# A change to a kernel

A Trainium2 kernel in raw Bass. Each change is traced through the code before it is run; then its result is given, and at the end why.

## The inputs

From the reference program:

~~~python
kernel_name = 'mk_early_fusion_d1_tok_img1024_r4_4a9458'
~~~

The reference program's inputs, by name, type and shape:

~~~text
x: float32 [64, 3, 64, 64]
txt: float32 [64, 128, 256]
L0_tok_W: float32 [256, 768]
L0_tok_b: float32 [256]
L0_tok_pos_emb: float32 [16, 256]
L0_attn_qkv_w: float32 [768, 256]
L0_attn_qkv_b: float32 [768]
L0_attn_fc_w: float32 [256, 256]
L0_attn_fc_b: float32 [256]
L0_ffn_w_ln1: float32 [256]
L0_ffn_Wq: float32 [256, 1024]
L0_ffn_Wkva: float32 [256, 64]
L0_ffn_Wkvb: float32 [32, 512]
L0_ffn_Wo: float32 [1024, 256]
L0_ffn_w_ln2: float32 [256]
L0_ffn_Wgate: float32 [256, 8]
L0_ffn_expert_bias: float32 [8]
L0_ffn_Wg: float32 [8, 256, 128]
L0_ffn_Wu: float32 [8, 256, 128]
L0_ffn_Wd: float32 [8, 128, 256]
L0_ffn_sWg: float32 [1, 256, 128]
L0_ffn_sWu: float32 [1, 256, 128]
L0_ffn_sWd: float32 [1, 128, 256]
~~~

## The kernel

This version passes the check below. Parts that the changes do not touch are left out, as marked.

~~~python
from contextlib import ExitStack
import numpy as np
import concourse.bass as bass
from concourse import mybir
F32 = mybir.dt.float32
F32R = mybir.dt.float32r
BF16 = mybir.dt.bfloat16
ALU = mybir.AluOpType
ACT = mybir.ActivationFunctionType
AX = mybir.AxisListType
P = 128
SEQS, IMG_TOK, TXT_TOK, D = 64, 16, 128, 256
T = IMG_TOK + TXT_TOK
DT = D // P
HEADS, GROUPS, HPG = 16, 4, 4
Q = 32
REM = T - P
PAD_T = P + Q
HD1 = D // HEADS
SPLIT = 6
# ... lines 21 to 25 left out
EXPERTS, ALL_E, TOPK, INNER = 8, 9, 2, 128
NEG = -1.0e30
CHUNK = 512
def need(engine, semaphore, value):
    if isinstance(value, int) and value <= 0:
        return
    engine.wait_ge(semaphore, value)
# ... lines 33 to 49 left out
def embed_phase(nc, dram, embedded, seqs):
# ... lines 51 to 53 left out
    with ExitStack() as ctx:
        sb = lambda name, shape, dt=F32: ctx.enter_context(nc.sbuf_tensor(name, shape, dt))
# ... lines 56 to 61 left out
        with nc.Block() as block:
# ... lines 63 to 82 left out
            def _(dve):
                n = width // IMG_TOK
                for c in range(chunks):
                    dve.wait_ge(sem["product"], c + 1)
                    for t in range(DT):
                        last = dve.scalar_tensor_tensor(
# ... lines 89 to 91 left out
                    last.then_inc(sem["embedded"], 1)
def attn1_phase(nc, dram, embedded, h1_scratch, seqs):
    with ExitStack() as ctx:
        sb = lambda name, shape, dt=F32: ctx.enter_context(nc.sbuf_tensor(name, shape, dt))
# ... lines 96 to 106 left out
        onehot_f = sb("a_onehot_f", [40, HEADS, P])
        onehot_rem_f = sb("a_onehot_rem_f", [41, HEADS, Q])
        onehot = sb("a_onehot", [40, HEADS, P], BF16)
        onehot_rem = sb("a_onehot_rem", [41, HEADS, Q], BF16)
# ... lines 111 to 126 left out
        stacks = [sb(f"a_stacks{i}", [SPLIT * HD1, 2 * HEADS * T + Q - REM], BF16) for i in range(2)]
        spill = [nc.dram_tensor(f"a_spill{i}", [PARTS, P, GROUPS * T], BF16).ap() for i in range(2)]
        v_main = [sb(f"a_v{i}", [P, HEADS, Q]) for i in range(2)]
        v_rem = [sb(f"a_vrem{i}", [P, GROUPS, P]) for i in range(2)]
        nmax = sb("a_nmax", [P, HEADS + GROUPS])
        nmax_parts = sb("a_nmax_parts", [P, 2, HEADS + GROUPS], BF16)
# ... lines 133 to 141 left out
        ps = ctx.enter_context(nc.psum_tensor("a_psum", [P, 8, 512], F32))
        sem = names(ctx, nc, "a", "weights const xload xs mean xc sq sqs var lnv rstd xn xnr res q qk c1 r1 c2 c3 spill0 spill1 spill2 stack "
                    "v vout vr vrout s max nm1 nm2 nmt nt st exp pv ou z lnz rz ot fc h1 store")
        EV = sem
        heads = range(HPG)
        def stacked(p, which, h, a, b):
            at = ((h % HPG * 2 + which) * GROUPS + h // HPG) * T
            return stacks[p][:, at + a:at + b]
# ... lines 150 to 163 left out
        def stack(sp, n, q):
            row, plane, src = GROUPS * T, P * GROUPS * T, spill[q]
            def write(part, made):
                if part == 0:
                    need_all(sp, (EV[made], 2 * n + 2), (EV["stack"], 16 * STACKS * (n - 1)))
# ... lines 169 to 171 left out
            def read(slot, a, b):
                dst = stacks[q][slot * HD1:(slot + 1) * HD1, 0:2 * HEADS * T].rearrange("d (j w c) -> d j w c", w=2, j=HPG)
                if a == b:
                    sp.dma_start(dst.rearrange("d j w c -> d (j w) c"),
                                 bass.AP(tensor=src.tensor, offset=src.offset + a * plane,
                                         ap=[[row, HD1], [HD1 * row, 2 * HPG], [1, row]])).then_inc(EV["stack"], 16)
                else:
                    for w, part in enumerate((a, b)):
                        sp.dma_start(dst[:, :, w, :],
                                     bass.AP(tensor=src.tensor, offset=src.offset + part * plane + w * HD1 * row,
                                             ap=[[row, HD1], [Q * row, HPG], [1, row]])).then_inc(EV["stack"], 16)
            write(0, "c1")
            write(1, "c2")
            need_all(sp, (EV["spill0"], 16 * (n + 1)), (EV["st"], GROUPS * (n - 1)))
# ... lines 186 to 227 left out
        def scores(pe, s, p, g):
            if g == 0:
                pe.wait_ge(EV["stack"], 16 * STACKS * (s + 1))
# ... lines 231 to 240 left out
            for j in heads:
                h = HPG * g + j
                mm = pe.matmul(b[Q * j:Q * j + Q, 0, 2 * T:3 * T], stacked(p, 0, h, P, PAD_T), stacked(p, 1, h, 0, T),
# ... lines 244 to 250 left out
        def scores_t(pe, s, p, g, v_read=None):
# ... lines 252 to 256 left out
            if g == 1:
                pe.wait_ge(EV["vout"], v_read)
# ... lines 259 to 265 left out
            for j in heads:
                h = HPG * g + j
                o = b[Q * j:Q * j + Q, 0, 2 * T:3 * T]
                pe.matmul(o, stacked(p, 1, h, P, PAD_T), stacked(p, 0, h, 0, T), start=True, stop=False)
                mm = pe.matmul(o, onehot_rem[:, h, :], nt[:, j, :], start=False, stop=True)
            mm.then_inc(EV["st"], 1)
        def weigh(pe, s, p, g):
# ... lines 273 to 281 left out
            for j in heads:
                mm = pe.matmul(b[Q * j:Q * j + Q], v_main[p][:, HPG * g + j, :], prob[g % 2][:, j, :],
# ... lines 284 to 292 left out
        def centre(dve, n, q):
            dve.wait_ge(EV["mean"], n + 1)
            dve.tensor_tensor(xc[:], x[q][:], spread(ps[:, 7, 0:T], 1, DT), ALU.subtract).then_inc(EV["xc"], 1)
# ... lines 296 to 305 left out
        def v_out(dve, n, q):
            dve.wait_ge(EV["v"], n + 1)
            dve.tensor_tensor(v_main[q][:, :, 0:HD1], ps[:, 4, 0:D].rearrange("p (h d) -> p h d", d=HD1),
                              bv[:].rearrange("p (h d) -> p h d", d=HD1), ALU.add).then_inc(EV["vout"], 1)
        def v_rem_out(dve, n, q):
            dve.wait_ge(EV["vr"], n + 1)
            for j in heads:
                r = slice(Q * j, Q * j + Q)
                last = dve.scalar_tensor_tensor(
                    out=v_rem[q][r, :, Q * j:Q * j + HD1],
# ... lines 316 to 319 left out
            last.then_inc(EV["vrout"], 1)
        def maxima(dve, s, g):
# ... lines 322 to 325 left out
            dve.tensor_reduce(nmax[:, HEADS + g:HEADS + g + 1], b[:, 0, 2 * T:3 * T], AX.X, ALU.max,
                              negate=True).then_inc(EV["max"], 1)
        def split_max(dve, s):
# ... lines 329 to 331 left out
            dve.tensor_tensor(nmax_parts[:, 1, :], nmax[:], nmax_parts[:, 0, :], ALU.subtract).then_inc(EV["nm2"], 1)
# ... lines 333 to 337 left out
        def sums(dve, s, g):
# ... lines 339 to 341 left out
            dve.stream_shuffle(z[:, g, :], ou[:, g, :], [HD1 + i % HD1 for i in range(Q)]).then_inc(EV["z"], 1)
        def residual(dve, s, p):
# ... lines 344 to 346 left out
            for t in range(DT):
                last = dve.scalar_tensor_tensor(out=h1[p][:, t, :], in0=ps[:, 6, t * T:(t + 1) * T],
                                                scalar=fcb[:, t:t + 1], in1=res[p][:, t, :], op0=ALU.add, op1=ALU.add)
            last.then_inc(EV["h1"], 1)
# ... lines 351 to 358 left out
        def repeat_last(act, n):
            act.wait_ge(EV["xn"], n + 1)
            act.activation(xn_rem[:].rearrange("p t (r j) -> p t r j", j=REM), spread(xn[:, :, P:T], 2, P // REM),
                           ACT.Copy).then_inc(EV["xnr"], 1)
        def first_part(act, n, which):
            act.wait_ge(EV["qk"], 2 * n + which + 1)
            need(act, EV["stack"], 16 * STACKS * n)
            act.activation(parts[0][:, which], qk[:, which], ACT.Copy).then_inc(EV["c1"], 1)
        def second_part(act, n, which):
            act.wait_ge(EV["r1"], 2 * n + which + 1)
            act.activation(parts[1][:, which], rest[:, which], ACT.Copy).then_inc(EV["c2"], 1)
        def max_rows(act, s):
            act.wait_ge(EV["nmt"], s + 1)
            act.activation(nt[0:40, :, 0:P], spread(ps[0:40, 7, 0:P], 1, HPG), ACT.Copy, scale=nt_rows[:, 0:1])
            act.activation(nt[0:40, :, P:T], ps[0:40, 7, 0:P].rearrange("p (j q) -> p j q", q=Q)[:, :, 0:REM],
                           ACT.Copy, scale=nt_rows[:, 1:2]).then_inc(EV["nt"], 1)
        def exps(act, s, g):
            act.wait_ge(EV["st"], GROUPS * s + g + 1)
# ... lines 377 to 396 left out
        def rest_one(pool, n, which):
            pool.wait_ge(EV["c1"], 2 * n + which + 1)
            pool.tensor_tensor(rest[:, which], qk[:, which], parts[0][:, which], ALU.subtract).then_inc(EV["r1"], 1)
        def third_part(pool, n, which):
            pool.wait_ge(EV["c2"], 2 * n + which + 1)
            pool.tensor_tensor(parts[2][:, which], rest[:, which], parts[1][:, which], ALU.subtract).then_inc(EV["c3"], 1)
# ... lines 403 to 416 left out
        with nc.Block() as block:
            @block.sync
            def _(sp):
# ... lines 420 to 424 left out
                stack(sp, 0, 0)
                def step(s, p, first, has_next, has_norm):
                    if has_norm:
                        load_x(sp, s + 2, p)
                    if has_next:
                        stack(sp, s + 1, 1 - p)
# ... lines 431 to 436 left out
            def _(pe):
# ... lines 438 to 447 left out
                def step(s, p, first, has_next, has_norm):
                    n, m = s + 1, s + 2
                    if has_next:
# ... lines 451 to 456 left out
                    if has_next:
                        project_v(pe, n)
                        project_v_rem(pe, n)
                    turn_max(pe, s, m if has_next else n)
# ... lines 461 to 465 left out
                    scores_t(pe, s, p, 1, m if has_next else n)
# ... lines 467 to 477 left out
            def _(dve):
# ... lines 479 to 483 left out
                for i in range(2):
                    dve.memset(stacks[i][:, 2 * HEADS * T:], 0.0)
                dve.memset(nt[Q:], 1.0)
                dve.memset(nt[0:Q], 0.0).then_inc(sem["const"], 1)
# ... lines 488 to 501 left out
                for i in range(2):
                    for j in heads:
                        r = slice(Q * j, Q * j + Q)
                        last = dve.tensor_copy(v_rem[i][r, :, Q * j + HD1:Q * j + Q],
                                               spread(spread(rem_mask[r, 0], 1, GROUPS), 2, HD1))
                last.then_inc(sem["const"], 1)
# ... lines 508 to 510 left out
                def step(s, p, first, has_next, has_norm):
# ... lines 512 to 514 left out
                    if has_next:
# ... lines 516 to 522 left out
                    if has_next:
# ... lines 524 to 539 left out
            def _(act):
# ... lines 541 to 551 left out
                def step(s, p, first, has_next, has_norm):
# ... lines 553 to 555 left out
                    if has_next:
# ... lines 557 to 574 left out
            def _(pool):
# ... lines 576 to 584 left out
                def step(s, p, first, has_next, has_norm):
# ... lines 586 to 590 left out
                    if has_next:
# ... lines 592 to 600 left out
def attn2_phase(nc, dram, h1_scratch, x2_scratch, seqs):
    with ExitStack() as ctx:
        sb = lambda name, shape, dt=F32: ctx.enter_context(nc.sbuf_tensor(name, shape, dt))
        RT = HPG + 1
# ... lines 605 to 609 left out
        wq_rope = sb("b_wq_rope", [P, DT, GROUPS, P])
        wkva = sb("b_wkva", [P, DT, P])
        w_ln = sb("b_w_ln", [P, DT])
        rope_cos = sb("b_rope_cos", [P, RT, T])
        rope_sin = sb("b_rope_sin", [P, RT, T])
        ones_avg = sb("b_ones_avg", [P, P])
        ones = sb("b_ones", [P, Q])
        eps = sb("b_eps", [P, 1])
        waited = sb("b_waited", [1, 1])
        masks_f = sb("b_masks_f", [P, 2 * P + T + REM])
        masks = sb("b_masks", [P, 2 * P + T + REM], BF16)
        mask_main, mask_main_t = masks[:, 0:P], masks[:, P:2 * P]
        mask_rem, mask_rem_t = masks[:, 2 * P:2 * P + T], masks[0:REM, 2 * P + T:]
        ident_f = sb("b_ident_f", [P, P])
        ident = sb("b_ident", [P, P], BF16)
        onehot_f = sb("b_onehot_f", [40, HEADS + GROUPS, P])
        onehot = sb("b_onehot", [40, HEADS + GROUPS, P], BF16)
        x = [sb(f"b_x{i}", [P, DT, T]) for i in range(2)]
        xs = sb("b_xs", [P, T])
        xc = sb("b_xc", [P, DT, T])
        sq = sb("b_sq", [P, DT, T])
        sqs = sb("b_sqs", [P, T])
        ln_var = sb("b_ln_var", [P, T])
        rstd = sb("b_rstd", [P, T])
        norm_a = sb("b_norm_a", [P, T])
        norm_b = sb("b_norm_b", [P, T])
        ln_rms = sb("b_ln_rms", [P, T])
        inv_rms = sb("b_inv_rms", [P, T])
# ... lines 638 to 652 stand in the diff
        nmax_parts = sb("b_nmax_parts", [P, 2, HEADS + GROUPS], BF16)
        nt = sb("b_nt", [40, P], BF16)
        prob = [sb(f"b_prob{i}", [P, HPG, P]) for i in range(2)]
        prob_q = sb("b_prob_q", [P, GROUPS, HPG, REM])
        prob_qq = sb("b_prob_qq", [REM, GROUPS, HPG, REM])
        ouz = sb("b_ouz", [P, 2, GROUPS, T])
        lnz = sb("b_lnz", [P, GROUPS, T])
        rz = sb("b_rz", [P, GROUPS, T])
        ot = sb("b_ot", [P, GROUPS, T])
# ... lines 662 to 674 stand in the diff
            token = n * T
            need_all(sp, (EV["xc"], n - 1), (EV["xload"], 16 * n))
            sp.dma_start(x[q][:], h1_scratch[:, :, bass.ds(token, T)]).then_inc(EV["xload"], 16)
        def stack(sp, n, q):
            for slot, (made, src) in enumerate((("qnh", nope[0]), ("rhi", roped_hi[q]), ("qnl", nope[1]), ("rlo", roped_lo[q]))):
                if slot == 0:
                    need_all(sp, (EV["expr_in"], n - 1), (EV["st"], GROUPS * (n - 1)), (EV[made], n + 1))
                else:
                    sp.wait_ge(EV[made], n + 1)
                for j in range(HPG):
                    sp.dma_start(stacks[q][Q * slot:Q * slot + Q, j * GROUPS * T:(j + 1) * GROUPS * T].bitcast(F32),
                                 src[Q * j:Q * j + Q, 0:GROUPS, :].rearrange("p g j -> p (g j)").bitcast(F32)).then_inc(EV["stack"], 16)
        def store_x2(sp, s, p):
            token = s * T
            need_all(sp, (EV["x2"], s + 1), (EV["store"], 16 * (s + 1)))
            sp.dma_start(x2_scratch[:, :, bass.ds(token, T)], x2[p][:]).then_inc(EV["store"], 16)
        def mean(pe, n):
            pe.wait_ge(EV["xs"], n + 1)
            need(pe, EV["nt"], n - 1)
            pe.matmul(ps[:, 6, 0:T], ones_avg[:], xs[:], start=True, stop=True).then_inc(EV["mean"], 1)
        def var(pe, n):
            pe.wait_ge(EV["sqs"], n + 1)
            pe.wait_ge(EV["xc"], n + 1)
            pe.matmul(ps[:, 6, 0:T], ones_avg[:], sqs[:], start=True, stop=True).then_inc(EV["var"], 1)
        def project_nope(pe, n):
            pe.wait_ge(EV["raw"], n + 1)
            for g in range(GROUPS):
                for k in range(DT):
                    mm = pe.matmul(ps[:, 4 + g // 2, (g % 2) * T:(g % 2 + 1) * T], wq_nope[:, k, g, :], xr[:, k, :],
                                   start=(k == 0), stop=(k == DT - 1))
            mm.then_inc(EV["qn"], 1)
        def project_rope(pe, n):
            pe.wait_ge(EV["xr"], n + 1)
            need(pe, EV["exp"], GROUPS * (n - 1))
            for g in range(RT):
                for k in range(DT):
                    w = wq_rope[:, k, g, :] if g < GROUPS else wkva[:, k, :]
                    mm = pe.matmul(ps[:, 4 + g // 3, (g % 3) * T:(g % 3 + 1) * T], w, xr[:, k, :],
                                   start=(k == 0), stop=(k == DT - 1))
            mm.then_inc(EV["qr"], 1)
        def project_v(pe, n):
            pe.wait_ge(EV["qnl"], n + 1)
            for k in range(DT):
                pe.matmul(ps[:, 4, 0:LAT], xr[:, k, 0:P], wkva[:, k, 0:LAT], start=(k == 0), stop=(k == DT - 1))
            for k in range(DT):
# ... lines 720 to 740 stand in the diff
            need(pe, EV["nb"], n_var)
            pe.matmul(ps[0:40, 6, 0:P], nmax_parts[:].rearrange("p a c -> p (a c)"), ident[:],
                      start=True, stop=True).then_inc(EV["nmt"], 1)
        def scores_t(pe, s, p, G, v_read=None):
            if G == 0:
                pe.wait_ge(EV["vout"], v_read)
            need(pe, EV["exp"], GROUPS * s + G - 1)
            b = ps[:, 4 + G % 2, :]
            q = places(p)[:, HPG * G:HPG * G + HPG, 0:P]
            pe.matmul(b, ident[:], spread(mask_main_t, 1, HPG), start=True, stop=False)
            pe.matmul(b, roped_hi[p][:, GROUPS, 0:P], q, start=False, stop=False)
            pe.matmul(b, roped_lo[p][:, GROUPS, 0:P], q, start=False, stop=False)
            if G == 0:
                pe.wait_ge(EV["nt"], s + 1)
            for m in members:
                mm = pe.matmul(b[:, m * P:(m + 1) * P], onehot[:, HPG * G + m, :], nt[:], start=False, stop=(m == HPG - 1))
            mm.then_inc(EV["st"], 1)
        def scores_t_rem(pe, s, p, n_var):
            pe.wait_ge(EV["nt"], s + 1)
            pe.wait_ge(EV["nb"], n_var)
            b, bb = ps[:, 6, 0:2 * P], ps[0:REM, 6, 2 * P:4 * P]
            q = places(p)[:, :, P:T]
            rem_max = nt[:].rearrange("r (m q) -> r m q", q=Q)[:, :, 0:REM]
            w = HPG * REM
            pe.matmul(b, roped_hi[p][:, GROUPS, 0:P], q, start=True, stop=False)
            pe.matmul(b, roped_lo[p][:, GROUPS, 0:P], q, start=False, stop=False)
            for G in range(GROUPS):
                pe.matmul(b[:, G * w:(G + 1) * w], onehot[:, HEADS + G, :], rem_max, start=False, stop=(G == GROUPS - 1))
            pe.matmul(bb, roped[p][:, GROUPS, P:T], q.bitcast(F32), start=True, stop=False)
            pe.matmul(bb, ident[0:REM, 0:REM], spread(mask_rem_t, 1, HEADS), start=False, stop=False)
            for G in range(GROUPS):
                mm = pe.matmul(bb[:, G * w:(G + 1) * w], onehot[:, HEADS + G, 0:REM], rem_max, start=False, stop=(G == GROUPS - 1))
            mm.then_inc(EV["expr_in"], 1)
        def weigh(pe, s, p, G):
            pe.wait_ge(EV["exp"], GROUPS * s + G + 1)
            for m in members:
                pe.matmul(ps[Q * m:Q * m + Q, G, 0:P], v_main[p][:], prob[G % 2][:, m, :], start=True, stop=True)
            for m in members:
                mm = pe.matmul(ps[Q * m:Q * m + Q, G, P:2 * P], ones[:], prob[G % 2][:, m, :], start=True, stop=True)
            mm.then_inc(EV["pv"], 1)
        def weigh_rem(pe, s, p):
            pe.wait_ge(EV["expr"], s + 1)
            need(pe, EV["x2"], s)
            for m in members:
                for i, (v, vr) in enumerate(((v_main[p][:], v_rem[p][:]), (ones[:], ones[0:REM, :]))):
                    o = ps[Q * m:Q * m + Q, 7, i * HPG * REM:(i + 1) * HPG * REM]
                    pe.matmul(o, v, prob_q[:, :, m, :], start=True, stop=False)
                    mm = pe.matmul(o, vr, prob_qq[:, :, m, :], start=False, stop=True)
            mm.then_inc(EV["pvr"], 1)
        def project_out(pe, s):
            pe.wait_ge(EV["ot"], s + 1)
            pe.wait_ge(EV["oz"], s + 1)
            for t in range(DT):
                for G in range(GROUPS):
                    mm = pe.matmul(ps[:, 7, t * T:(t + 1) * T], wo[:, G, t * P:(t + 1) * P], ot[:, G, :],
                                   start=(G == 0), stop=(G == GROUPS - 1))
            mm.then_inc(EV["wo"], 1)
        def centre(dve, n, q):
            dve.wait_ge(EV["mean"], n + 1)
            need(dve, EV["x1"], n)
            dve.tensor_tensor(xc[:], x[q][:], spread(ps[:, 6, 0:T], 1, DT), ALU.subtract).then_inc(EV["xc"], 1)
        def rms_terms(dve, n):
            dve.wait_ge(EV["rstd"], n + 1)
            dve.tensor_tensor(norm_a[:], rstd[:], ps[:, 6, 0:T], ALU.mult).then_inc(EV["na"], 1)
            dve.wait_ge(EV["na"], n + 1)
            dve.tensor_tensor(norm_b[:], norm_a[:], rstd[:], ALU.mult).then_inc(EV["nb"], 1)
        def rms_norm(dve, n):
            dve.wait_ge(EV["ir"], n + 1)
            dve.tensor_tensor(both[:], rstd[:], inv_rms[:], ALU.mult).then_inc(EV["both"], 1)
            dve.wait_ge(EV["both"], n + 1)
            need(dve, EV["v"], n)
            for t in range(DT):
                last = dve.scalar_tensor_tensor(out=xr[:, t, :], in0=xc[:, t, :], scalar=w_ln[:, t:t + 1], in1=both[:],
# ... lines 814 to 823 stand in the diff
            dve.memset(waited[:], 0.0)
            dve.stream_shuffle(swapped[:].rearrange("p a b -> p (a b)"), raw[:].rearrange("p a b -> p (a b)"),
                               [i ^ 1 for i in range(Q)]).then_inc(EV["swap"], 1)
            dve.wait_ge(EV["swap"], n + 1)
            dve.tensor_tensor(with_sin[:], swapped[:], rope_sin[:], ALU.mult).then_inc(EV["sin"], 1)
        def rotate(dve, n, q):
            dve.wait_ge(EV["sin"], n + 1)
            dve.wait_ge(EV["cos"], n + 1)
            dve.tensor_tensor(roped[q][:], with_sin[:], with_cos[:], ALU.add).then_inc(EV["rope"], 1)
        def v_out(dve, n, q):
            dve.wait_ge(EV["v"], n + 1)
            dve.tensor_copy(v_main[q][:], ps[:, 4, 0:LAT])
            dve.tensor_copy(v_rem[q][:], ps[0:REM, 4, LAT:2 * LAT]).then_inc(EV["vout"], 1)
        def maxima(dve, s, G):
            dve.wait_ge(EV["s"], GROUPS * s + G + 1)
            dve.tensor_reduce(nmax[:, HPG * G:HPG * G + HPG], ps[:, G % 2, :].rearrange("p (m k) -> p m k", m=HPG),
                              AX.X, ALU.max, negate=True)
            dve.tensor_reduce(nmax[:, HEADS + G:HEADS + G + 1], ps[:, 2 + G % 2, 0:T], AX.X, ALU.max,
                              negate=True).then_inc(EV["max"], 1)
        def split_max(dve, s):
            dve.wait_ge(EV["max"], GROUPS * (s + 1))
            dve.tensor_copy(nmax_parts[:, 0, :], nmax[:]).then_inc(EV["nm1"], 1)
            dve.wait_ge(EV["nm1"], s + 1)
            dve.tensor_tensor(nmax_parts[:, 1, :], nmax[:], nmax_parts[:, 0, :], ALU.subtract).then_inc(EV["nm2"], 1)
        def weighed_out(dve, s, G):
            dve.wait_ge(EV["pv"], GROUPS * s + G + 1)
            if G == 0:
                need(dve, EV["ot"], s)
            dve.tensor_copy(ouz[:, :, G, 0:P], ps[:, G, 0:2 * P].rearrange("p (a q) -> p a q", a=2)).then_inc(EV["ou"], 1)
        def weighed_rem_out(dve, s):
            dve.wait_ge(EV["pvr"], s + 1)
            w = HPG * REM
            for i in range(2):
                last = dve.tensor_copy(ouz[:, i, :, P:T], ps[:, 7, i * w:(i + 1) * w].rearrange("p (g q) -> p g q", q=REM))
            last.then_inc(EV["oz"], 1)
        def residual(dve, s, p):
            dve.wait_ge(EV["wo"], s + 1)
            need(dve, EV["store"], 16 * (s + 1))
            dve.wait_ge(EV["x1"], s + 1)
            dve.tensor_tensor(x2[p][:], ps[:, 7, 0:2 * T].rearrange("p (t j) -> p t j", t=DT), x1[p][:],
                              ALU.add).then_inc(EV["x2"], 1)
        def square(act, n):
            act.wait_ge(EV["xc"], n + 1)
            act.activation(sq[:], xc[:], ACT.Square).then_inc(EV["sq"], 1)
        def inv_std(act, n):
            act.wait_ge(EV["var"], n + 1)
            act.activation(ln_var[:], ps[:, 6, 0:T], ACT.Ln, bias=eps[:]).then_inc(EV["lnv"], 1)
            act.wait_ge(EV["lnv"], n + 1)
            act.activation(rstd[:], ln_var[:], ACT.Exp, scale=-0.5).then_inc(EV["rstd"], 1)
        def inv_mean_square(act, n):
            act.wait_ge(EV["nb"], n + 1)
            act.activation(ln_rms[:], norm_b[:], ACT.Ln, bias=eps[:]).then_inc(EV["lnr"], 1)
            act.wait_ge(EV["lnr"], n + 1)
            act.activation(inv_rms[:], ln_rms[:], ACT.Exp, scale=-0.5).then_inc(EV["ir"], 1)
        def nope_high(act, n):
# ... lines 879 to 893 stand in the diff
        def exps(act, s, G):
            act.wait_ge(EV["st"], GROUPS * s + G + 1)
            need(act, EV["pv"], GROUPS * s + G - 1)
            act.activation(prob[G % 2][:], ps[:, 4 + G % 2, :].rearrange("p (m q) -> p m q", m=HPG), ACT.Exp,
                           scale=0.125).then_inc(EV["exp"], 1)
        def exps_rem(act, s):
            act.wait_ge(EV["expr_in"], s + 1)
            act.activation(prob_q[:].rearrange("p a b q -> p (a b q)"), ps[:, 6, 0:2 * P], ACT.Exp, scale=0.125)
            act.activation(prob_qq[:].rearrange("p a b q -> p (a b q)"), ps[0:REM, 6, 2 * P:4 * P], ACT.Exp,
                           scale=0.125).then_inc(EV["expr"], 1)
        def inv_sums(act, s):
            act.wait_ge(EV["oz"], s + 1)
            act.activation(lnz[:], ouz[:, 1], ACT.Ln).then_inc(EV["lnz"], 1)
            act.wait_ge(EV["lnz"], s + 1)
            act.activation(rz[:], lnz[:], ACT.Exp, scale=-1.0).then_inc(EV["rz"], 1)
        def add_tiles(pool, n, q):
            pool.wait_ge(EV["xload"], 16 * (n + 1))
            need(pool, EV["mean"], n)
            pool.tensor_tensor(xs[:], x[q][:, 0, :], x[q][:, 1, :], ALU.add).then_inc(EV["xs"], 1)
        def add_squares(pool, n):
            pool.wait_ge(EV["sq"], n + 1)
            pool.tensor_tensor(sqs[:], sq[:, 0, :], sq[:, 1, :], ALU.add).then_inc(EV["sqs"], 1)
        def layer_norm(pool, n, q):
            pool.wait_ge(EV["rstd"], n + 1)
            need(pool, EV["x2"], n - 1)
            pool.tensor_tensor(x1[q][:], xc[:], spread(rstd[:], 1, DT), ALU.mult).then_inc(EV["x1"], 1)
        def times_cos(pool, n):
# ... lines 921 to 928 stand in the diff
                need(pool, EV["wo"], s)
            pool.tensor_tensor(ot[:], ouz[:, 0], rz[:], ALU.mult).then_inc(EV["ot"], 1)
        def each_step(engine, step):
            step(0, 0, True, True, True)
            if seqs > 4:
                with engine.Fori(0, (seqs - 4) // 2) as i:
                    step(i * 2 + 1, 1, False, True, True)
                    step(i * 2 + 2, 0, False, True, True)
            step(seqs - 3, 1, False, True, True)
            step(seqs - 2, 0, False, True, False)
            step(seqs - 1, 1, False, False, False)
        with nc.Block() as block:
            @block.sync
            def _(sp):
                for dst, name in ((wqn_t, "wqn_t"), (wkb_t, "wkb_t"), (wo_n, "wo_n"), (wq_rope, "wq_rope"), (wkva, "wkva"),
                                  (w_ln, "w_ln1"), (rope_cos, "rope_cos"), (rope_sin, "rope_sin"), (masks_f, "masks"),
                                  (ident_f, "ident"), (onehot_f, "onehot2")):
                    sp.dma_start(dst[:], dram[name]).then_inc(sem["weights"], 16)
                load_x(sp, 0, 0)
                load_x(sp, 1, 1)
                stack(sp, 0, 0)
                def step(s, p, first, has_next, has_norm):
                    if has_norm:
                        load_x(sp, s + 2, p)
                    if has_next:
                        stack(sp, s + 1, 1 - p)
                    if not first:
                        store_x2(sp, s - 1, 1 - p)
# ... lines 957 to 960 left out
            def _(pe):
                pe.wait_ge(sem["weights"], 176)
                for j in range(HPG):
                    for t in range(DT):
                        for g in range(GROUPS):
                            r = slice(Q * j, Q * j + Q)
                            pe.matmul(ps[:, j, (t * GROUPS + g) * LAT:(t * GROUPS + g + 1) * LAT],
                                      wqn_t[r, g, t * P:(t + 1) * P], wkb_t[r, g, :], start=True, stop=True)
                for j in range(HPG):
                    for g in range(GROUPS):
                        r = slice(Q * j, Q * j + Q)
                        mm = pe.matmul(ps[Q * g:Q * g + Q, 4 + j, 0:D], wkb_t[r, g, :], wo_n[r, g, :], start=True, stop=True)
# ... lines 973 to 982 left out
                def step(s, p, first, has_next, has_norm):
                    n, m = s + 1, s + 2
                    if has_next:
                        project_rope(pe, n)
                    scores(pe, s, p, 0)
                    if has_next:
                        project_nope(pe, n)
                    scores(pe, s, p, 1)
                    scores(pe, s, p, 2)
                    scores(pe, s, p, 3)
                    if has_next:
                        project_v(pe, n)
                    if not first:
                        project_out(pe, s - 1)
                    turn_max(pe, s, m if has_next else n)
                    scores_t(pe, s, p, 0, m if has_next else n)
                    if has_norm:
                        mean(pe, m)
                    scores_t(pe, s, p, 1)
                    weigh(pe, s, p, 0)
                    scores_t(pe, s, p, 2)
                    if has_norm:
                        var(pe, m)
                    weigh(pe, s, p, 1)
                    scores_t(pe, s, p, 3)
                    scores_t_rem(pe, s, p, s + 3 if has_norm else seqs)
                    weigh(pe, s, p, 2)
                    weigh(pe, s, p, 3)
                    weigh_rem(pe, s, p)
                each_step(pe, step)
                project_out(pe, seqs - 1)
            @block.vector
            def _(dve):
                dve.memset(ones_avg[:], 1.0 / D).then_inc(sem["const"], 1)
                dve.memset(ones[:], 1.0).then_inc(sem["const"], 1)
                dve.memset(eps[:], EPS)
                dve.memset(waited[:], 0.0).then_inc(sem["store"], 16)
                for i in range(2):
                    dve.memset(stacks[i][:, HEADS * T:].bitcast(F32), 0.0)
                dve.wait_ge(sem["weights"], 176)
                dve.tensor_copy(masks[:], masks_f[:]).then_inc(sem["const"], 1)
                dve.tensor_copy(ident[:], ident_f[:]).then_inc(sem["const"], 1)
                dve.tensor_copy(onehot[:], onehot_f[:]).then_inc(sem["const"], 2)
                dve.wait_ge(sem["absorb"], 1)
                for j in range(HPG):
                    last = dve.tensor_copy(wq_nope[:].rearrange("p t g (j r) -> p j (t g) r", j=HPG)[:, j],
                                           ps[:, j, 0:D].rearrange("p (a r) -> p a r", r=LAT))
                last.then_inc(sem["absorbed"], 1)
                dve.tensor_copy(wo[:], ps[:, 4:8, 0:D]).then_inc(sem["absorbed"], 1)
                centre(dve, 0, 0)
                rms_terms(dve, 0)
                rms_norm(dve, 0)
                turn(dve, 0)
                rotate(dve, 0, 0)
                nope_low(dve, 0)
                v_out(dve, 0, 0)
                centre(dve, 1, 1)
                rms_terms(dve, 1)
                rms_norm(dve, 1)
                def step(s, p, first, has_next, has_norm):
                    n, m = s + 1, s + 2
                    if has_next:
                        turn(dve, n)
                    maxima(dve, s, 0)
                    if has_next:
                        rotate(dve, n, 1 - p)
                        nope_low(dve, n)
                    maxima(dve, s, 1)
                    maxima(dve, s, 2)
                    maxima(dve, s, 3)
                    split_max(dve, s)
                    if has_next:
                        v_out(dve, n, 1 - p)
                    if not first:
                        residual(dve, s - 1, 1 - p)
                    if has_norm:
                        centre(dve, m, p)
                    weighed_out(dve, s, 0)
                    if has_norm:
                        rms_terms(dve, m)
                    weighed_out(dve, s, 1)
                    if has_norm:
                        rms_norm(dve, m)
                    weighed_out(dve, s, 2)
                    weighed_out(dve, s, 3)
                    weighed_rem_out(dve, s)
                each_step(dve, step)
                residual(dve, seqs - 1, 1)
            @block.scalar
            def _(act):
                act.preload_act_table_set("natural_log_exp_and_others")
                act.wait_ge(sem["const"], 6)
                square(act, 0)
                inv_std(act, 0)
                inv_mean_square(act, 0)
                rope_raw(act, 0)
                nope_high(act, 0)
                rope_high(act, 0, 0)
                square(act, 1)
                inv_std(act, 1)
# ... lines 1083 to 1092 stand in the diff
                    exps(act, s, 0)
                    if has_norm:
                        square(act, m)
                    exps(act, s, 1)
                    if has_norm:
                        inv_std(act, m)
                    exps(act, s, 2)
                    if has_norm:
                        inv_mean_square(act, m)
                    exps(act, s, 3)
                    exps_rem(act, s)
                each_step(act, step)
                inv_sums(act, seqs - 1)
            @block.gpsimd
            def _(pool):
                add_tiles(pool, 0, 0)
                add_squares(pool, 0)
                layer_norm(pool, 0, 0)
                times_cos(pool, 0)
                rope_low(pool, 0, 0)
                add_tiles(pool, 1, 1)
                add_squares(pool, 1)
                def step(s, p, first, has_next, has_norm):
                    n, m = s + 1, s + 2
                    if not first:
                        divide(pool, s - 1)
                    if has_norm:
                        add_tiles(pool, m, p)
                    if has_next:
# ... lines 1122 to 1128 left out
def moe_phase(nc, dram, h1_scratch, x2_scratch, out_dram, tokens, width):
    chunks = tokens // width
    tiles = width // P
    with ExitStack() as ctx:
        sb = lambda name, shape, dt=F32: ctx.enter_context(nc.sbuf_tensor(name, shape, dt))
# ... lines 1134 to 1170 left out
        misc = ctx.enter_context(nc.psum_tensor("m_misc", [P, 512], F32))
# ... lines 1172 to 1234 left out
        def normalise(dve, n, q):
# ... lines 1236 to 1238 left out
            for t in range(DT):
                last = dve.scalar_tensor_tensor(out=xn[:, t, :], in0=x2[q][:, t, :], scalar=w_ln[:, t:t + 1], in1=rstd[:],
                                                op0=ALU.mult, op1=ALU.mult)
            last.then_inc(sem["xn"], 1)
        def weights_low(dve, i):
            dve.wait_ge(sem["split_hi"], i + 1)
            dve.tensor_tensor(up_parts[1][:, i], raw_up[i % 2][:], up_parts[0][:, i].bitcast(F32), ALU.subtract)
            dve.tensor_tensor(down_parts[1][:, i], raw_down[i % 2][:], down_parts[0][:, i].bitcast(F32),
                              ALU.subtract).then_inc(sem["split_lo"], 1)
        def choose(dve, n):
# ... lines 1249 to 1252 left out
            at = misc[:, 0:tiles * EXPERTS].rearrange("p (i e) -> p i e", e=EXPERTS)
            dve.tensor_tensor(logit[:], at, spread(gate_bias[:], 1, tiles), ALU.add).then_inc(route, 1)
# ... lines 1255 to 1269 left out
            dve.tensor_tensor(diff[:], top2[:], top[:], ALU.subtract).then_inc(sem["diff"], 1)
# ... lines 1271 to 1277 left out
        def shares(dve, n):
# ... lines 1279 to 1294 left out
            dve.tensor_tensor(comb_parts[:, :, 1, :], comb[:], comb_parts[:, :, 0, :].bitcast(F32), ALU.subtract).then_inc(route, 1)
# ... lines 1296 to 1306 left out
        def finish(dve, c, p):
# ... lines 1308 to 1310 left out
            for t in range(DT):
                last = dve.tensor_tensor(out[p][:, t, :], y[t][:, 0:width], both[p][:, t, :], ALU.add)
            last.then_inc(sem["out"], 1)
# ... lines 1314 to 1321 left out
        def norm_high(act, n, q):
            act.wait_ge(sem["xn"], n + 1)
            need(act, sem["gu"], ALL_E * (n - 1))
            act.activation(xn_parts[q][0][:], xn[:], ACT.Copy).then_inc(sem["xnh"], 1)
        def weights_high(act, i):
            act.wait_ge(sem[f"raw{i % 2}"], 32 * (i // 2 + 1))
            act.activation(up_parts[0][:, i], raw_up[i % 2][:], ACT.Copy)
            act.activation(down_parts[0][:, i], raw_down[i % 2][:], ACT.Copy).then_inc(sem["split_hi"], 1)
# ... lines 1330 to 1332 left out
        def share_rows(act, n, q):
            act.wait_ge(sem["combT"], n + 1)
            need(act, sem["share"], EXPERTS * (n - 1))
            act.activation(comb_rows[q][:], misc[0:2 * EXPERTS, 0:width], ACT.Copy).then_inc(sem["rows"], 1)
# ... lines 1337 to 1340 left out
        def hidden_high(act, c, p, i):
# ... lines 1342 to 1344 left out
            act.activation(hidden_parts[b][0][:], hidden[b][:], ACT.Copy).then_inc(sem["hi"], 1)
# ... lines 1346 to 1348 left out
        def norm_low(pool, n, q):
            pool.wait_ge(sem["xnh"], n + 1)
            pool.tensor_tensor(xn_parts[q][1][:], xn[:], xn_parts[q][0][:].bitcast(F32), ALU.subtract).then_inc(sem["xnl"], 1)
# ... lines 1352 to 1354 left out
        def hidden_low(pool, c, p, i):
            b = (p + i) % 2
            pool.wait_ge(sem["hi"], ALL_E * c + i + 1)
            pool.tensor_tensor(hidden_parts[b][1][:], hidden[b][:], hidden_parts[b][0][:].bitcast(F32),
                               ALU.subtract).then_inc(sem["lo"], 1)
# ... lines 1360 to 1367 left out
        with nc.Block() as block:
            @block.sync
            def _(sp):
# ... lines 1371 to 1374 left out
                for i in places:
                    need(sp, sem["split_lo"], i - 1)
                    sp.dma_start(raw_up[i % 2][:], dram["up"][:, i]).then_inc(sem[f"raw{i % 2}"], 16)
                    sp.dma_start(raw_down[i % 2][:], dram["down"][:, i]).then_inc(sem[f"raw{i % 2}"], 16)
# ... lines 1379 to 1497 left out
def host_layouts(a):
# ... lines 1499 to 1511 left out
    w = a["L0_attn_qkv_w"].T.reshape(D, HEADS, 3, HD1)
    b = a["L0_attn_qkv_b"].reshape(HEADS, 3, HD1)
# ... lines 1514 to 1517 left out
    fcw = np.zeros((HPG, Q, GROUPS, D), np.float32)
# ... lines 1519 to 1532 left out
    up = np.stack([np.concatenate([a["L0_ffn_s" + w], a["L0_ffn_" + w]]) for w in ("Wg", "Wu")])
# ... lines 1534 to 1540 left out
    cos, sin = (np.repeat(c(angle).T, 2, 0).astype(np.float32) for c in (np.cos, np.sin))
    sin[0::2] *= -1
    cos_tiles, sin_tiles = np.ones((P, HPG + 1, T), np.float32), np.zeros((P, HPG + 1, T), np.float32)
    for quadrant in range(4):
        r = slice(Q * quadrant, Q * quadrant + Q)
        cos_tiles[r, :HPG], sin_tiles[r, :HPG] = cos[:, None], sin[:, None]
        if quadrant % 2:
            cos_tiles[r, HPG], sin_tiles[r, HPG] = cos, sin
    f["rope_cos"], f["rope_sin"] = cos_tiles, sin_tiles
    one, two = np.arange(P)[:, None], np.arange(P)[None, :]
    masks = np.zeros((P, 2 * P + T + REM), np.float32)
    masks[:, 0:P][two > one] = NEG
    masks[:, P:2 * P][one > two] = NEG
    last = np.where(one % Q < REM, P + one % Q, T)
    masks[:, 2 * P:2 * P + T][np.arange(T)[None, :] > last] = NEG
    masks[:REM, 2 * P + T:][one[:REM] > two[:, :REM]] = NEG
    f["masks"] = masks
    row, place = np.arange(2 * (HEADS + GROUPS))[:, None] % (HEADS + GROUPS), np.arange(HEADS + GROUPS)[None, :]
    f["onehot2"] = np.broadcast_to((row == place).astype(np.float32)[:, :, None], (40, HEADS + GROUPS, P))
    rows = np.arange(P)
    f["rem_mask"] = (rows % Q < REM).astype(np.float32)[:, None]
    f["ident"] = np.eye(P, dtype=np.float32)
    cols = np.arange(HEADS + GROUPS)
    owns = np.zeros((HEADS + GROUPS, HEADS), np.float32)
    for h in range(HEADS):
        owns[h, h] = owns[HEADS + h // HPG, h] = 1
    f["onehot1"] = np.broadcast_to(np.concatenate([owns, owns])[:, :, None], (40, HEADS, P))
    rem = np.zeros((41, HEADS, Q), np.float32)
    rem[:40, :, :REM] = np.concatenate([owns, owns])[:, :, None]
    rem[40, :, REM:] = NEG
    f["onehot1_rem"] = rem
    main = np.concatenate([cols < HEADS] * 2)
    f["nt_rows"] = np.stack([main, ~main], 1).astype(np.float32)
    return {k: np.ascontiguousarray(v) for k, v in f.items()}
def build(nc, dram, out, seqs):
    h1 = nc.dram_tensor("h1_scratch", [P, DT, seqs * T], F32).ap()
    x2 = nc.dram_tensor("x2_scratch", [P, DT, seqs * T], F32).ap()
# ... lines 1578 to 1594 left out
~~~

## The check

Each version is built for the chip and then run in the instruction-level simulator with its race detector on. The run must end, and the outputs must be finite and agree with the reference within bounds. A version can fail by a data race, a semaphore race, a deadlock, NaN or inf, wrong values, a read of memory that it has not written, or a refusal by the build. The simulator fills memory that was never written with NaN and refuses most reads of bytes that still belong to an earlier tile.

## Change 1, to the kernel above

~~~diff
--- before.py
+++ after.py
@@ -638,15 +638,19 @@
         both = sb("b_both", [P, T])
         x1 = [sb(f"b_x1{i}", [P, DT, T]) for i in range(2)]
         xr = sb("b_xr", [P, DT, T])
+        nope_b = sb("b_nope_b", [P, GROUPS, T], BF16)
         nope = [sb(f"b_nope{i}", [P, GROUPS, T], F32R) for i in range(2)]
         raw = sb("b_raw", [P, RT, T])
         swapped = sb("b_swapped", [P, RT, T])
         with_cos = sb("b_with_cos", [P, RT, T])
         with_sin = sb("b_with_sin", [P, RT, T])
         roped = [sb(f"b_roped{i}", [P, RT, T]) for i in range(2)]
+        roped_b = [sb(f"b_roped_b{i}", [P, RT, T], BF16) for i in range(2)]
+        keys_b = [sb(f"b_keys_b{i}", [P, T], BF16) for i in range(2)]
         roped_hi = [sb(f"b_roped_hi{i}", [P, RT, T], F32R) for i in range(2)]
         roped_lo = [sb(f"b_roped_lo{i}", [P, RT, T], F32R) for i in range(2)]
         stacks = [sb(f"b_stacks{i}", [P, HEADS * T + Q - REM], F32R) for i in range(2)]
+        stack_b = sb("b_stack_b", [P, GROUPS, HPG * T + Q - REM], BF16)
         v_main = [sb(f"b_v{i}", [P, LAT]) for i in range(2)]
         v_rem = [sb(f"b_vrem{i}", [REM, LAT]) for i in range(2)]
         nmax = sb("b_nmax", [P, HEADS + GROUPS])
@@ -662,13 +666,12 @@
         x2 = [sb(f"b_x2{i}", [P, DT, T]) for i in range(2)]
         ps = ctx.enter_context(nc.psum_tensor("b_psum", [P, 8, 512], F32))
         sem = names(ctx, nc, "b", "weights const absorb absorbed xload xs mean xc sq sqs var lnv rstd na nb lnr ir both x1 xr "
-                    "qn qr qnh qnl raw cos swap sin rope rhi rlo stack v vout "
+                    "qn qr qnh qnl raw cos swap sin rope rope_b rhi rlo kb stack cast nope_b v vout "
                     "s max nm1 nm2 nmt nt st exp expr_in expr pv pvr ou oz lnz rz ot wo x2 store")
         EV = sem
         members = range(HPG)
-        def place(p, G, m, a, b):
-            at = (HPG * G + m) * T
-            return stacks[p][:, at + a:at + b]
+        def place_b(G, m, a, b):
+            return stack_b[:, G, m * T + a:m * T + b]
         def places(p):
             return stacks[p][:, 0:HEADS * T].rearrange("p (h j) -> p h j", j=T)
         def load_x(sp, n, q):
@@ -720,21 +723,25 @@
                 mm = pe.matmul(ps[0:REM, 4, LAT:2 * LAT], xr[:, k, P:T], wkva[:, k, 0:LAT], start=(k == 0), stop=(k == DT - 1))
             mm.then_inc(EV["v"], 1)
         def scores(pe, s, p, G):
+            pe.wait_ge(EV["cast"], GROUPS * s + G + 1)
             if G == 0:
-                pe.wait_ge(EV["stack"], 16 * 16 * (s + 1))
+                pe.wait_ge(EV["kb"], s + 1)
                 need(pe, EV["ou"], GROUPS * s - 1)
             elif G == 1:
                 need(pe, EV["ou"], GROUPS * s)
             else:
                 need(pe, EV["max"], GROUPS * s + G - 1)
             b, br = ps[:, G % 2, :], ps[:, 2 + G % 2, 0:T]
-            keys = roped[p][:, GROUPS, :]
+            keys = roped_b[p][:, GROUPS, :], keys_b[p][:]
             pe.matmul(b, ident[:], spread(mask_main, 1, HPG), start=True, stop=False)
             for m in members:
-                pe.matmul(b[:, m * P:(m + 1) * P], place(p, G, m, 0, P).bitcast(F32), keys[:, 0:P], start=False, stop=(m == HPG - 1))
+                for i in range(2):
+                    pe.matmul(b[:, m * P:(m + 1) * P], place_b(G, m, 0, P), keys[i][:, 0:P], start=False,
+                              stop=(m == HPG - 1 and i == 1))
             pe.matmul(br, ident[:], mask_rem, start=True, stop=False)
             for m in members:
-                mm = pe.matmul(br[Q * m:Q * m + Q], place(p, G, m, P, PAD_T).bitcast(F32), keys, start=False, stop=True)
+                for i in range(2):
+                    mm = pe.matmul(br[Q * m:Q * m + Q], place_b(G, m, P, PAD_T), keys[i], start=False, stop=(i == 1))
             mm.then_inc(EV["s"], 1)
         def turn_max(pe, s, n_var):
             pe.wait_ge(EV["nm2"], s + 1)
@@ -814,10 +821,11 @@
                                                 op0=ALU.mult, op1=ALU.mult)
             last.then_inc(EV["xr"], 1)
         def nope_low(dve, n):
-            dve.wait_ge(EV["qnh"], n + 1)
+            dve.wait_ge(EV["nope_b"], n + 1)
+            dve.tensor_copy(nope[0][:], nope_b[:]).then_inc(EV["qnh"], 1)
             for c in range(2):
                 last = dve.tensor_tensor(nope[1][:, 2 * c:2 * c + 2, :], ps[:, 4 + c, 0:2 * T].rearrange("p (g j) -> p g j", g=2),
-                                         nope[0][:, 2 * c:2 * c + 2, :].bitcast(F32), ALU.subtract)
+                                         nope_b[:, 2 * c:2 * c + 2, :], ALU.subtract)
             last.then_inc(EV["qnl"], 1)
         def turn(dve, n):
             dve.wait_ge(EV["raw"], n + 1)
@@ -879,15 +887,23 @@
             act.wait_ge(EV["qn"], n + 1)
             need(act, EV["stack"], 16 * 16 * n)
             for c in range(2):
-                last = act.activation(nope[0][:, 2 * c:2 * c + 2, :], ps[:, 4 + c, 0:2 * T].rearrange("p (g j) -> p g j", g=2), ACT.Copy)
-            last.then_inc(EV["qnh"], 1)
+                last = act.activation(nope_b[:, 2 * c:2 * c + 2, :], ps[:, 4 + c, 0:2 * T].rearrange("p (g j) -> p g j", g=2), ACT.Copy)
+            last.then_inc(EV["nope_b"], 1)
         def rope_raw(act, n):
             act.wait_ge(EV["qr"], n + 1)
             act.activation(raw[:, 0:3, :], ps[:, 4, 0:3 * T].rearrange("p (g j) -> p g j", g=3), ACT.Copy)
             act.activation(raw[:, 3:5, :], ps[:, 5, 0:2 * T].rearrange("p (g j) -> p g j", g=2), ACT.Copy).then_inc(EV["raw"], 1)
         def rope_high(act, n, q):
             act.wait_ge(EV["rope"], n + 1)
-            act.activation(roped_hi[q][:], roped[q][:], ACT.Copy).then_inc(EV["rhi"], 1)
+            act.activation(roped_b[q][:], roped[q][:], ACT.Copy).then_inc(EV["rope_b"], 1)
+            act.wait_ge(EV["rope_b"], n + 1)
+            act.activation(roped_hi[q][:], roped_b[q][:], ACT.Copy).then_inc(EV["rhi"], 1)
+        def cast(act, s, p, G):
+            if G == 0:
+                act.wait_ge(EV["stack"], 16 * 16 * (s + 1))
+                need(act, EV["s"], GROUPS * s)
+            c = slice(G * HPG * T, (G + 1) * HPG * T + Q - REM)
+            act.activation(stack_b[:, G], stacks[p][:, c].bitcast(F32), ACT.Copy).then_inc(EV["cast"], 1)
         def max_rows(act, s):
             act.wait_ge(EV["nmt"], s + 1)
             act.activation(nt[:], ps[0:40, 6, 0:P], ACT.Copy).then_inc(EV["nt"], 1)
@@ -921,8 +937,10 @@
             pool.wait_ge(EV["raw"], n + 1)
             pool.tensor_tensor(with_cos[:], raw[:], rope_cos[:], ALU.mult).then_inc(EV["cos"], 1)
         def rope_low(pool, n, q):
-            pool.wait_ge(EV["rhi"], n + 1)
-            pool.tensor_tensor(roped_lo[q][:], roped[q][:], roped_hi[q][:].bitcast(F32), ALU.subtract).then_inc(EV["rlo"], 1)
+            pool.wait_ge(EV["rope_b"], n + 1)
+            need(pool, EV["st"], GROUPS * (n - 1))
+            pool.tensor_tensor(roped_lo[q][:], roped[q][:], roped_b[q][:], ALU.subtract).then_inc(EV["rlo"], 1)
+            pool.tensor_tensor(keys_b[q][:], roped[q][:, GROUPS, :], roped_b[q][:, GROUPS, :], ALU.subtract).then_inc(EV["kb"], 1)
         def divide(pool, s):
             pool.wait_ge(EV["rz"], s + 1)
             if isinstance(s, int):
@@ -1083,10 +1101,15 @@
                 inv_mean_square(act, 1)
                 def step(s, p, first, has_next, has_norm):
                     n, m = s + 1, s + 2
+                    cast(act, s, p, 0)
+                    cast(act, s, p, 1)
                     if not first:
                         inv_sums(act, s - 1)
                     if has_next:
                         rope_raw(act, n)
+                    cast(act, s, p, 2)
+                    cast(act, s, p, 3)
+                    if has_next:
                         nope_high(act, n)
                         rope_high(act, n, 1 - p)
                     max_rows(act, s)
~~~

### Trace

1. The hunks, in order.
   - New SBUF: `nope_b` [P,4,144] BF16, `roped_b` x2 [P,5,144] BF16, `keys_b` x2 [P,144] BF16, `stack_b` [P,4,592] BF16.
   - New semaphores `rope_b`, `kb`, `cast`, `nope_b`. `place` becomes `place_b`.
   - `scores` waits `cast` and `kb` instead of `stack`, and multiplies bf16 stationary slices by two bf16 key parts into banks G%2 and 2+G%2.
   - `nope_low` (DVE) now also writes `nope[0]` and increments `qnh`.
   - `nope_high` writes `nope_b`. `rope_high` writes `roped_b`, then `roped_hi`. A new ACT `cast` copies `stacks[p]` into `stack_b`.
   - `rope_low` (Pool) waits `rope_b`, subtracts `roped_b`, and also writes `keys_b`.
   - The ACT step gains four casts.

2. Space and names. The growth is 1152+2880+576+4736 = 9344 bytes per partition. The printed attn2 tensors, plus the absorb weights as their uses imply, come to about 133 KB. The Trainium skill's SBUF page gives about 208 KiB usable, so the growth is far from the limit. Semaphores go from 54 to 58, under the 256 on the core, of which some are reserved.

3. Do the `stack_b` indices stay inside? `HPG*T + Q - REM` = 576+16 = 592. `place_b(G, 3, P, PAD_T)` covers 432+128 to 432+160 = 592, which is the end. `cast` for G=0 reads 0..592, for G=1 576..1168, and for G=3 1728..2320. The last equals the width `HEADS*T + Q - REM` = 2304+16. Both sides have 592 elements.

4. Is every byte that `cast` reads written? The 16 DMAs of `stack` cover four slots of 32 rows and four blocks of 576 columns, hence columns 0..2304 on all 128 partitions. Columns 2304..2320 come from `dve.memset(stacks[i][:, HEADS * T:]...)`. ACT waits `const` 6, the total of 1+1+1+1+2, whose last increment is on a later DVE instruction. For G<3 the 16 extra columns are the next head's, finite data for unused score rows, and the mask matmul gives every row its values.

5. Does `cast` overwrite `stack_b` under a reader? For s=0 the need is zero. For s=1, G=0 waits `s` >= 4, the end of `scores(0,3)`. For s=5 it waits 20, all groups of s=4. Casts 1 to 3 sit behind that wait on ACT. The last, s=seqs-1, waits 4(seqs-1). `scores(s,G)` waits `cast` >= 4s+G+1, so at s=5, G=2 it needs 23, exactly that cast. Both directions are ordered.

6. `stacks[q]` has a new reader, ACT. `stack(n)` slot 0 waits `st` >= 4(n-1), meaning every `scores_t` of n-2. PE issued those after waiting for the four casts of n-2, so the casts are finished. `scores_t` reads `places(p)` with no `stack` wait of its own on PE; the chain is `stack` >= 256(s+1), ACT, `cast`, PE. The same chain carries `rhi` and `rlo` for `roped_hi[p]` and `roped_lo[p]`.

7. Can the `stack` wait be met by a mixture of two rounds? Before, `qnh` followed ACT's `need(act, EV["stack"], 256*n)`. Now `qnh` comes from DVE after `nope_b` >= n+1, and that increment still follows the ACT wait. For n=1, no DMA of round 1 starts before `stack` reaches 256. The shared-semaphore hazard of the Trainium skill's DMA page does not open.

8. `nope_b` is single. `nope_high(n)` writes after `stack` >= 256n; those DMAs followed `qnl` >= n, the last DVE read of `nope_b` for n-1. `nope[0]` and `nope[1]` are rewritten by DVE after `nope_b` n+1, so the DMA reads of n-1 are over. Banks 4 and 5 are read by ACT, then by DVE after `nope_b`; `project_v` waits `qnl`. No two engines meet in a bank there.

9. `roped_b[q]` for n=s+1 is rewritten while n-2=s-1 may be in use? ACT has already passed `cast(s,0)` with `s` >= 4s, so `scores(s-1)` has read it. Pool's last read at n-2 is the `keys_b` subtraction with `kb`, which PE waited for before those scores. `roped_hi[q]` is reread by PE until `scores_t_rem(n-2)`: `rope` n+1 follows `raw`, which follows `qr`, from matmuls issued after step s-1. The skill's TensorE page states that matmuls complete in program order, so this holds.

10. `rope_low` lost the `rhi` wait. It reads `roped_b`, covered by `rope_b`, and `roped`, covered through ACT's wait on `rope`. `roped_lo[q]` had DMA readers at n-2, finished before `nope_high(n)` and hence before `rope_b`. `keys_b[q]` was read by `scores(n-2)`, finished before `rope_b(n)` too. `roped_hi` still has its SP wait on `rhi`.

11. Deadlock, first trips. In step 0 ACT's `cast(0)` needs `stack` 256, fed by prologue work: `nope_high(0)`, `rope_high(0)`, `nope_low(0)`, `rope_low(0)`, none of which needs a cast. Pool's new need at n=1 is `st` >= 0. In step 1 `cast` needs stack 512, all produced in step 0: `nope_high(1)` waits `qn`, which PE issues after `scores(0,0)`, whose cast is first on ACT.

12. Deadlock, middle step s. PE's `scores(s,1)` follows `project_nope(n)`, which needs `raw` from `rope_raw`. That sits behind casts 0 and 1 and `inv_sums(s-1)`, which needs `oz` s from step s-1. Casts 2 and 3 wait on nothing new. DVE `nope_low(n)` needs `nope_high(n)`, which needs `qn`, issued before `scores(s,1)`; `scores(s,3)` needs `maxima(s,1)`, behind `nope_low`, and nothing in that chain needs `scores(s,3)`. Pool's `st` >= 4s belongs to step s-1. At s=seqs-1 only the casts remain. No cycle forms.

13. Legality and values. bf16 by bf16 into fp32 PSUM is an ordinary matmul; the 32-row outputs start at 0/32/64/96. The start flags remain one per bank, on the mask matmul. Mixed-dtype subtraction takes one PSUM input on DVE and none on Pool. The query is bf16 high plus bf16 of the low part, and the key likewise, near 2^-17 relative. These scores feed only the row maximum, which `split_max` itself holds in two bf16 parts. `scores_t` carries the real exponent with F32R high and low parts. The maximum's small error cancels between numerator and sum.

14. Forecast. No step left a fault open. The riskiest new access is the rewrite of the single `stack_b` under the scores of the previous sequence; `need(act, EV["s"], GROUPS * s)` closes it. The remaining doubt is an unprinted prologue line or the tightness of the comparison. A pass is expected.

Verdict before the run: it passes the check (chance of passing: 88 in 100).

### Result

The version passed the check.

## Why change 1 passed

A near version failed with a data race:

~~~text
RaceCondition: Single-core race (core 0)
READ(b_stack_b) without proper synchronization with prior op WRITE(b_stack_b) which is Activation instruction #1298, but this READ is only synchronized with Activation instructions through #1297.
Prior Instruction I-4523 : ACT Activation out=[dt.bfloat16@b_stack_b_set+576:[[2320, 128], [1, 576]]] in=[dt.float32@b_stacks0_set+576:[[2320, 128], [1, 576]], 0, 1, 0] func=ActivationFunctionType.Copy  update:S[b_cast]++1
[cut]
~~~

From that version to this one:

~~~diff
--- before.py
+++ after.py
@@ -651,5 +651,5 @@
         roped_lo = [sb(f"b_roped_lo{i}", [P, RT, T], F32R) for i in range(2)]
         stacks = [sb(f"b_stacks{i}", [P, HEADS * T + Q - REM], F32R) for i in range(2)]
-        stack_b = sb("b_stack_b", [P, HEADS * T + Q - REM], BF16)
+        stack_b = sb("b_stack_b", [P, GROUPS, HPG * T + Q - REM], BF16)
         v_main = [sb(f"b_v{i}", [P, LAT]) for i in range(2)]
         v_rem = [sb(f"b_vrem{i}", [REM, LAT]) for i in range(2)]
@@ -672,6 +672,5 @@
         members = range(HPG)
         def place_b(G, m, a, b):
-            at = (HPG * G + m) * T
-            return stack_b[:, at + a:at + b]
+            return stack_b[:, G, m * T + a:m * T + b]
         def places(p):
             return stacks[p][:, 0:HEADS * T].rearrange("p (h j) -> p h j", j=T)
@@ -904,6 +903,6 @@
                 act.wait_ge(EV["stack"], 16 * 16 * (s + 1))
                 need(act, EV["s"], GROUPS * s)
-            c = slice(G * HPG * T, (G + 1) * HPG * T)
-            act.activation(stack_b[:, c], stacks[p][:, c].bitcast(F32), ACT.Copy).then_inc(EV["cast"], 1)
+            c = slice(G * HPG * T, (G + 1) * HPG * T + Q - REM)
+            act.activation(stack_b[:, G], stacks[p][:, c].bitcast(F32), ACT.Copy).then_inc(EV["cast"], 1)
         def max_rows(act, s):
             act.wait_ge(EV["nmt"], s + 1)
@@ -1039,5 +1038,4 @@
                 for i in range(2):
                     dve.memset(stacks[i][:, HEADS * T:].bitcast(F32), 0.0)
-                dve.memset(stack_b[:, HEADS * T:], 0.0)
                 dve.wait_ge(sem["weights"], 176)
                 dve.tensor_copy(masks[:], masks_f[:]).then_inc(sem["const"], 1)
~~~

The easiest place to break is the tail of each group's slice. The remainder matmul of head m=3 uses `place_b(G, m, P, PAD_T)`, 32 columns although the head has only 16 left: 432+128=560 to 592. `stack_b` now has 592 columns per group, and `cast` fills all of them, since `c` ends at `(G + 1) * HPG * T + Q - REM`. `scores` waits `cast` >= `GROUPS * s + G + 1`, so one wait covers every column it reads.

In the near version `stack_b` was flat and `cast` wrote 576 columns. For G=0 the same read, 560 to 592, entered columns 576 to 592, which cast 1 writes. The message names that write, `b_stack_b_set+576` with 576 elements, instruction #1298, while the READ is synchronized only through #1297. The reader is not printed; it is likely the m=3 remainder matmul of `scores(pe, s, p, 0)`.

The deciding rule is in the code and the message: a consumer's semaphore count must cover every producer of the bytes it reads that nothing else, such as a barrier, orders before it. The rewrite for the next sequence is held by `need(act, EV["s"], GROUPS * s)`. How the chip behaves was not run.

The trace in hindsight. The forecast was right. Step 3 decided it with 592 columns on both sides and the tail ending at 592; step 5 added the matching wait, 23 at s=5, G=2. Recounted, 9344 bytes, 58 semaphores and the bound 2320 hold. The trace never asked whether the tail read could reach the next cast, and named the rewrite across sequences as riskiest instead. Step 10 lists only DMA readers of `roped_lo[q]`; PE reads it too, covered by the `qr` chain. The 133 KB in step 2 rested partly on left-out lines. The result settles, for the simulator, the build, the doubt about the unprinted prologue and the tightness of the comparison.

To carry over. When a buffer filled by one whole-sequence wait is replaced by per-group copies with per-group counts, check each padded read's last column against the range its own group's copy writes, not only against the buffer's end.
